# Attention phase: slot plan for the late projections, output projection and layer norm moved earlier, with matching changes on the scalar and pool engines

A Trainium2 kernel in raw Bass, reviewed for correctness before it was run.

## The reference

~~~python
import numpy as np
import jax
import jax.numpy as jnp
def _softmax(x, axis=-1):
    return jax.nn.softmax(x, axis=axis)
def _gelu(x):
    return jax.nn.gelu(x, approximate=True)
def _silu(x):
    return jax.nn.silu(x)
def _sigmoid(x):
    return jax.nn.sigmoid(x)
def _layernorm(x, axis=-1, eps=1e-05):
    m = jnp.mean(x, axis=axis, keepdims=True)
    v = jnp.var(x, axis=axis, keepdims=True)
    return (x - m) / jnp.sqrt(v + eps)
def _scatter_add(tgt, idx, src, axis=0):
    return tgt.at[idx].add(src)
def _segment_sum(src, seg, n):
    return jax.ops.segment_sum(src, seg, n)
kernel_name = 'mk_decoder_postln_d1_seqx_r4_9c2466'
def setup_inputs(seed: int=0):
    np.random.seed(seed)
    _w = jnp.asarray
    def _rec_inputs():
        import jax
        import jax.numpy as jnp
        _rk = jax.random.key(seed)
        x = 7.22e-05 + 1 * jax.random.normal(jax.random.fold_in(_rk, 1), (4, 512, 512), jnp.float32)
        _lenS = 512 - jax.random.randint(jax.random.fold_in(_rk, 7), (4,), 0, max(1, 512 // 4) + 1, jnp.int32)
        _lenS2 = 512 - jax.random.randint(jax.random.fold_in(_rk, 8), (4,), 0, max(1, 512 // 4) + 1, jnp.int32)
        _ctx_1024P = jax.random.normal(jax.random.fold_in(_rk, 11), (4, 16, 256), jnp.float32)
        _ctx_1024c = jax.random.dirichlet(jax.random.fold_in(_rk, 511), 0.3 * jnp.ones((16,), jnp.float32), (4, 512))
        _ctx_1024t = jnp.einsum('bsk,bkd->bsd', _ctx_1024c, _ctx_1024P)
        _ctx_1024t = _ctx_1024t * jax.lax.rsqrt(jnp.mean(jnp.square(_ctx_1024t)) + 1e-12) * 0.953939
        ctx_1024 = 2.81802e-05 + 1.00001 * (_ctx_1024t + 0.3 * jax.random.normal(jax.random.fold_in(_rk, 611), (4, 512, 256), jnp.float32))
        return (x, ctx_1024)
    x, ctx_1024 = _rec_inputs()
    def _L0_attn_setup():
        import jax, jax.numpy as jnp
        import numpy as np
        N_HEADS = 16
        def _rope_tables(seq_len, head_dim, dtype=jnp.float32):
            pos = jnp.arange(seq_len, dtype=jnp.float32)[:, None]
            exps = -jnp.arange(0, head_dim, 2, dtype=jnp.float32) / head_dim
            thetas = jnp.repeat(jnp.power(10000.0, exps), 2)
            angles = pos * thetas[None, :]
            return (jnp.cos(angles).astype(dtype), jnp.sin(angles).astype(dtype))
        def _apply_rope(x, cos, sin):
            x_even = x[..., 0::2]
            x_odd = x[..., 1::2]
            x_rot = jnp.stack((-x_odd, x_even), axis=-1).reshape(x.shape)
            return x * cos[None, :, None, :] + x_rot * sin[None, :, None, :]
        key = jax.random.key(seed)
        ks = jax.random.split(key, 5)
        B, S, E = (2, 512, 512)
        scale = 1.0 / np.sqrt(E)
        return {'x': jax.random.normal(ks[0], (B, S, E), dtype=jnp.float32), 'Wq': jax.random.normal(ks[1], (E, E), dtype=jnp.float32) * scale, 'bq': jnp.zeros((E,), dtype=jnp.float32), 'Wk': jax.random.normal(ks[2], (E, E), dtype=jnp.float32) * scale, 'bk': jnp.zeros((E,), dtype=jnp.float32), 'Wv': jax.random.normal(ks[3], (E, E), dtype=jnp.float32) * scale, 'bv': jnp.zeros((E,), dtype=jnp.float32), 'Wo': jax.random.normal(ks[4], (E, E), dtype=jnp.float32) * scale, 'bo': jnp.zeros((E,), dtype=jnp.float32)}
    _L0_attn_all = _L0_attn_setup()
    _L0_attn_in = {k: v for k, v in _L0_attn_all.items() if k in ('Wq', 'bq', 'Wk', 'bk', 'Wv', 'bv', 'Wo', 'bo')}
    del _L0_attn_all
    def _L0_xattn_setup():
        import jax, jax.numpy as jnp
        import numpy as np
        key = jax.random.key(seed)
        ks = jax.random.split(key, 6)
        B, L, N, C, D = (8, 128, 512, 256, 128)
        return {'teacher_logits': jax.random.normal(ks[0], (B, L, N), dtype=jnp.float32), 'teacher_features': jax.random.normal(ks[1], (B, N, C), dtype=jnp.float32), 'Wq': jax.random.normal(ks[2], (D, C), dtype=jnp.float32) * (1.0 / np.sqrt(C)), 'bq': jnp.zeros((D,), dtype=jnp.float32), 'Wk': jax.random.normal(ks[3], (D, C), dtype=jnp.float32) * (1.0 / np.sqrt(C)), 'bk': jnp.zeros((D,), dtype=jnp.float32)}
    _L0_xattn_all = _L0_xattn_setup()
    _L0_xattn_in = {k: v for k, v in _L0_xattn_all.items() if k in ('Wq', 'bq', 'Wk', 'bk')}
    del _L0_xattn_all
    def _L0_ffn_setup():
        import jax, jax.numpy as jnp
        import numpy as np
        DIM_IN = 512
        DIM_HIDDEN = 2048
        key = jax.random.key(seed)
        k_x, k_g, k_u, k_d = jax.random.split(key, 4)
        s_in = 1.0 / np.sqrt(DIM_IN)
        s_hid = 1.0 / np.sqrt(DIM_HIDDEN)
        x = jax.random.normal(k_x, (4, 512, DIM_IN), dtype=jnp.float32)
        w_gate = jax.random.uniform(k_g, (DIM_HIDDEN, DIM_IN), jnp.float32, -s_in, s_in)
        w_up = jax.random.uniform(k_u, (DIM_HIDDEN, DIM_IN), jnp.float32, -s_in, s_in)
        w_down = jax.random.uniform(k_d, (DIM_IN, DIM_HIDDEN), jnp.float32, -s_hid, s_hid)
        return {'x': x, 'w_gate': w_gate, 'w_up': w_up, 'w_down': w_down}
    _L0_ffn_all = _L0_ffn_setup()
    _L0_ffn_in = {k: v for k, v in _L0_ffn_all.items() if k in ('w_gate', 'w_up', 'w_down')}
    del _L0_ffn_all
    return {'x': x, 'ctx_1024': ctx_1024, 'L0_attn_Wq': _L0_attn_in['Wq'], 'L0_attn_bq': _L0_attn_in['bq'], 'L0_attn_Wk': _L0_attn_in['Wk'], 'L0_attn_bk': _L0_attn_in['bk'], 'L0_attn_Wv': _L0_attn_in['Wv'], 'L0_attn_bv': _L0_attn_in['bv'], 'L0_attn_Wo': _L0_attn_in['Wo'], 'L0_attn_bo': _L0_attn_in['bo'], 'L0_xattn_Wq': _L0_xattn_in['Wq'], 'L0_xattn_bq': _L0_xattn_in['bq'], 'L0_xattn_Wk': _L0_xattn_in['Wk'], 'L0_xattn_bk': _L0_xattn_in['bk'], 'L0_ffn_w_gate': _L0_ffn_in['w_gate'], 'L0_ffn_w_up': _L0_ffn_in['w_up'], 'L0_ffn_w_down': _L0_ffn_in['w_down']}
def reference(x, ctx_1024, L0_attn_Wq, L0_attn_bq, L0_attn_Wk, L0_attn_bk, L0_attn_Wv, L0_attn_bv, L0_attn_Wo, L0_attn_bo, L0_xattn_Wq, L0_xattn_bq, L0_xattn_Wk, L0_xattn_bk, L0_ffn_w_gate, L0_ffn_w_up, L0_ffn_w_down):
    import jax
    import jax.numpy as jnp
    def _L0_attn_ref(x, Wq, bq, Wk, bk, Wv, bv, Wo, bo):
        import jax, jax.numpy as jnp
        import numpy as np
        N_HEADS = 16
        def _rope_tables(seq_len, head_dim, dtype=jnp.float32):
            pos = jnp.arange(seq_len, dtype=jnp.float32)[:, None]
            exps = -jnp.arange(0, head_dim, 2, dtype=jnp.float32) / head_dim
            thetas = jnp.repeat(jnp.power(10000.0, exps), 2)
            angles = pos * thetas[None, :]
            return (jnp.cos(angles).astype(dtype), jnp.sin(angles).astype(dtype))
        def _apply_rope(x, cos, sin):
            x_even = x[..., 0::2]
            x_odd = x[..., 1::2]
            x_rot = jnp.stack((-x_odd, x_even), axis=-1).reshape(x.shape)
            return x * cos[None, :, None, :] + x_rot * sin[None, :, None, :]
        B, S, E = x.shape
        H = N_HEADS
        D = E // H
        cos, sin = _rope_tables(S, D, x.dtype)
        q = (x @ Wq + bq).reshape(B, S, H, D)
        k = (x @ Wk + bk).reshape(B, S, H, D)
        v = (x @ Wv + bv).reshape(B, S, H, D)
        q = _apply_rope(q, cos, sin)
        k = _apply_rope(k, cos, sin)
        scores = jnp.einsum('bshd,bthd->bhst', q, k) / jnp.sqrt(jnp.asarray(D, x.dtype))
        causal = jnp.triu(jnp.ones((S, S), dtype=bool), k=1)
        scores = jnp.where(causal[None, None], -jnp.inf, scores)
        attn = jax.nn.softmax(scores, axis=-1)
        out = jnp.einsum('bhst,bthd->bshd', attn, v).reshape(B, S, E)
        return out @ Wo + bo
    def _L0_xattn_ref(teacher_logits, teacher_features, Wq, bq, Wk, bk):
        import jax, jax.numpy as jnp
        import numpy as np
        query = jnp.einsum('bnc,dc->bnd', teacher_features, Wq) + bq
        key = jnp.einsum('bnc,dc->bnd', teacher_features, Wk) + bk
        energy = jnp.einsum('bnd,bmd->bnm', query, key)
        attention = jax.nn.softmax(energy, axis=-1)
        x_m = jnp.einsum('bln,bmn->blm', teacher_logits, attention)
        return x_m
    def _L0_ffn_ref(x, w_gate, w_up, w_down):
        import jax, jax.numpy as jnp
        import numpy as np
        DIM_IN = 512
        DIM_HIDDEN = 2048
        gate = jnp.einsum('bsd,hd->bsh', x, w_gate)
        up = jnp.einsum('bsd,hd->bsh', x, w_up)
        gated = jax.nn.silu(gate) * up
        return jnp.einsum('bsh,dh->bsd', gated, w_down)
    x = _layernorm(x + _L0_attn_ref(x, L0_attn_Wq, L0_attn_bq, L0_attn_Wk, L0_attn_bk, L0_attn_Wv, L0_attn_bv, L0_attn_Wo, L0_attn_bo), axis=-1)
    x = _layernorm(x + _L0_xattn_ref(x, ctx_1024, L0_xattn_Wq, L0_xattn_bq, L0_xattn_Wk, L0_xattn_bk), axis=-1)
    x = _layernorm(x + _L0_ffn_ref(x, L0_ffn_w_gate, L0_ffn_w_up, L0_ffn_w_down), axis=-1)
    return x
_drawn_inputs = setup_inputs
def setup_inputs(seed=0):
    import zlib
    import numpy as np
    out = dict(_drawn_inputs(seed))
    spreads = {'L0_attn_bq': (0.0, 0.615),
     'L0_attn_bk': (0.0, 0.8),
     'L0_attn_bv': (0.0, 0.1),
     'L0_attn_bo': (0.0, 0.1),
     'L0_xattn_bq': (0.0, 0.1),
     'L0_xattn_bk': (0.0, 0.8)}
    factors = {}
    for name, (base, spread) in spreads.items():
        noise = np.random.default_rng([zlib.crc32(name.encode()), seed]).standard_normal(out[name].shape)
        drawn = base * np.exp(spread * noise) if base else spread * noise
        out[name] = jnp.asarray(drawn.astype(out[name].dtype))
    for name, factor in factors.items():
        out[name] = (out[name] * factor).astype(out[name].dtype)
    return out
~~~

## The kernel before

This version passed the check below.

Parts that the change does not touch are left out, as marked.

~~~python
from contextlib import ExitStack
import numpy as np
import concourse.bass as bass
from concourse import mybir
F32 = mybir.dt.float32
F32R = mybir.dt.float32r
ALU = mybir.AluOpType
ACT = mybir.ActivationFunctionType
AX = mybir.AxisListType
P = 128
B, S, E = 4, 512, 512
H, D = 16, 32
CTX, DK = 256, 128
HID = 2048
ST = S // P
KT = E // P
CT = CTX // P
G = H // 4
TILES = 16
PROBS = 4
SLOTS = G * TILES
HT = HID // P
EPS = 1e-5
MASKED = -1e30
LAG = 3
ROW = (3, 2, 0, 1)
SWAP = [i ^ 1 for i in range(32)]
FIRST = TILES + 3
PLAN = {("r", 0): 21, ("v", 2): 22, ("t", 2): 27, ("q", 3): 27, ("k", 3): 31, ("v", 3): 35, ("r", 1): 39,
        ("t", 3): 41, ("q", 4): 47, ("k", 4): 51, ("r", 2): 55, ("v", 4): 56, ("t", 4): 61, ("q", 5): 61,
        ("k", 5): 65, ("r", 3): 69, ("v", 5): 70, ("t", 5): 75, ("q", 6): 75, ("k", 6): 79}
SPLIT_X = (39, 40, 41, 42)
OUTPUT = {73: 0, 75: 1, 77: 2, 79: 3}
def plan(turn):
    if turn == "first":
        return {(kind, g - G): t - SLOTS for (kind, g), t in PLAN.items() if t >= SLOTS and kind != "r"}
    return {(kind, g): t for (kind, g), t in PLAN.items() if turn == "loop" or g < G}
def halves(turn, later):
    keys = [(("q", 1), PLAN["q", G + 1] - SLOTS)] + list(plan("first").items()) + list(plan("loop").items())
    keys = [((kind, g), t + later) for (kind, g), t in keys if kind in "qk" and (turn != "last" or g < G)]
    return [(key, t) for key, t in keys if t in span(turn)]
def span(turn):
    return range(FIRST) if turn == "first" else range(FIRST, FIRST + SLOTS)
class Count:
    def __init__(self, sem, per, base=0):
        self.sem, self.per, self.base = sem, per, base
    def at(self, b, k):
        return b * self.per + (self.base + k)
def passed(eng, b, count):
    if not isinstance(b, int):
        eng.sem_inc(count.sem, 1)
def attention_phase(nc, ctx, d, x1_dram):
    def sb(name, shape, dt=F32):
        return ctx.enter_context(nc.sbuf_tensor(name, shape, dt))
    def sem(name, per=0, base=0):
        return Count(ctx.enter_context(nc.semaphore(name)), per, base)
    w_hi = sb("w_hi", [P, 3 * G, KT, P], F32R)
    w_lo = sb("w_lo", [P, 3 * G, KT, P], F32R)
    wo_hi = sb("wo_hi", [P, KT, E], F32R)
    wo_lo = sb("wo_lo", [P, KT, E], F32R)
    x_raw = sb("x_raw", [P, KT, S])
    xT_hi = sb("xT_hi", [P, KT, S], F32R)
    xT_lo = sb("xT_lo", [P, KT, S], F32R)
    res = sb("res", [P, ST, E])
    qs = sb("qs", [P, 2, 4, S], F32R)
    ks = sb("ks", [P, 2, 4, S], F32R)
    raw = sb("raw", [P, 2, S])
    swp = sb("swp", [P, S])
    rot = sb("rot", [P, S])
    qk_hi = sb("qk_hi", [P, 2, S], F32R)
    qk_lo = sb("qk_lo", [P, 2, S], F32R)
    vT = sb("vT", [P, S])
    vg = sb("vg", [P, 2, ST, P])
    prob = sb("prob", [P, PROBS, S])
    pT = sb("pT", [P, 4, 10 * P])
    nmax = sb("nmax", [P, 2, TILES])
    rsum = sb("rsum", [P, 2, ST, 4])
    rrec = sb("rrec", [P, TILES])
    rb = sb("rb", [P, ST, 4, D])
    o = sb("heads", [P, S])
    oT_hi = sb("oT_hi", [P, G, S], F32R)
    oT_lo = sb("oT_lo", [P, G, S], F32R)
    cos = sb("cos", [P, S])
    sin = sb("sin", [P, S])
    mask = sb("mask", [P, S])
    ident = sb("ident", [P, P])
    bcol = sb("bcol", [P, 3 * G])
    bo = sb("bo", [P, E])
    stats = sb("stats", [P, ST, 6])
    mv = sb("mv", [P, ST, 2])
    rstd = sb("rstd", [P, ST])
    veps = sb("veps", [P, ST])
    mhalf = sb("mhalf", [P, 1])
    def w_stage(c):
        if c < G - 1:
            return pT[:].rearrange("p h n -> p (h n)")[:, 3 * KT * P * c:3 * KT * P * (c + 1)]
        return res[:].rearrange("p s e -> p (s e)")[:, 0:3 * KT * P if c < G else KT * E]
    pj = ctx.enter_context(nc.psum_tensor("pj", [P, 2, S], F32))
    ps = ctx.enter_context(nc.psum_tensor("ps", [P, 2, S], F32))
    pa = ctx.enter_context(nc.psum_tensor("pa", [P, S], F32))
    pb = ctx.enter_context(nc.psum_tensor("pb", [P, S], F32))
    pc = ctx.enter_context(nc.psum_tensor("pc", [P, S], F32))
    pv = ctx.enter_context(nc.psum_tensor("pv", [P, S], F32))
    scratch = nc.dram_tensor("qk_scratch", (4 * P, S), F32, kind="Internal").ap()
    WEIGHTED = [(0, 0, 1, 6), (0, 1, 1, 8), (1, 1, 1, 9), (0, 2, 2, 0), (1, 2, 2, 2), (2, 2, 2, 4), (3, 3, 1, 7)]
    const_in = sem("const_in")
    sp_passed, dve_passed, pool_passed = (sem(f"{n}_passed") for n in ("sp", "dve", "pool"))
    w_in = [sem(f"w_in{c}") for c in range(G + 1)]
    w_hi_done, w_lo_done = sem("w_hi_done"), sem("w_lo_done")
    x_in = sem("x_in", 16, 16)
    xhi_done = sem("xhi_done", KT, KT)
    xlo_done = sem("xlo_done", KT, KT)
    pj_full = sem("pj_full", len(PLAN), 10)
    pj_moved = sem("pj_moved", len(PLAN), 10)
    swap_done = sem("swap_done", 2 * G, 2)
    sin_done = sem("sin_done", 2 * G, 2)
    cos_done = sem("cos_done", 2 * G, 2)
    rot_done = sem("rot_done", 2 * G, 2)
    qkhi_done = sem("qkhi_done", 2 * G, 2)
    qklo_done = sem("qklo_done", 2 * G, 2)
    stored = sem("stored", 64 * G, 64)
    stacked = sem("stacked", 128 * G, 128)
    s_done = sem("s_done", SLOTS)
    max_done = sem("max_done", SLOTS)
    exp_done = sem("exp_done", SLOTS)
    t_done = sem("t_done", SLOTS)
    a_moved, b_moved, c_moved = (sem(f"{n}_moved", H) for n in "abc")
    rec_done = sem("rec_done", G)
    rb_done = sem("rb_done", G)
    av_done = sem("av_done", G)
    o_done = sem("o_done", G)
    ohi_done, olo_done = sem("ohi_done", G), sem("olo_done", G)
    wo_done = sem("wo_done", ST)
    res_in = sem("res_in", 16)
    res_done = sem("res_done", ST)
    z_done = sem("z_done", ST)
    stats_done = sem("stats_done", ST)
    mv_done = sem("mv_done", ST)
    rstd_done = sem("rstd_done", ST)
    veps_done = sem("veps_done", ST)
    x1_done = sem("x1_done", ST)
    x1_stored = sem("x1_stored", 16, 16)
    half_done = sem("half_done")
    before = [("q", 0), ("k", 0), ("v", 0), ("t", 0), ("q", 1)] + list(plan("first"))
    USES = {turn: {key: n for n, key in enumerate(plan(turn))} | {key: n - len(before) for n, key in enumerate(before)}
            for turn in ("loop", "last")}
    USES["first"] = USES["loop"]
    def wait_moved(eng, b, turn, kind, g):
        eng.wait_ge(pj_moved.sem, pj_moved.at(b, USES[turn][kind, g] + 1))
    block = ctx.enter_context(nc.Block())
    @block.sync
    def _(sp):
        sp.dma_start(x_raw[:], d["xT"][0:P, :]).then_inc(x_in.sem, 16)
# ... lines 154 to 162 left out
        def stack(b, g):
            for u in range(2):
                m = 2 * (g - 1) + u
                rows = 2 * u * P
                if g and not u:
                    sp.wait_ge(stacked.sem, stacked.at(b, 128 * (g - 1)))
                    passed(sp, b, sp_passed)
# ... lines 170 to 209 left out
    def _(pe):
# ... lines 211 to 217 left out
        def projection(b, turn, kind, g, k):
            if k == 0:
                open_pj(b, turn, (kind, g))
                if kind == "q" and g in (0, G):
                    pe.wait_ge(xhi_done.sem, xhi_done.at(b, 0 if g < G else KT))
                    pe.wait_ge(xlo_done.sem, xlo_done.at(b, 0 if g < G else KT))
            bank = USES[turn][kind, g] % 2
            tile = 3 * (g % G) + "qkv".index(kind)
            for part, (w, x) in enumerate(((w_hi, xT_hi), (w_lo, xT_hi), (w_hi, xT_lo))):
                mm = pe.matmul(pj[:, bank, :], w[:, tile, k, :], x[:, k, :],
                               start=(part == 0 and k == 0), stop=(part == 2 and k == KT - 1))
            if k == KT - 1:
                close(mm, pj_full)
# ... lines 231 to 251 left out
        def transposes(b, t):
            h, s = t // ST, ROW[t % ST]
            pe.wait_ge(exp_done.sem, exp_done.at(b, t + 1))
            if h and s:
                moved = (c_moved, b_moved, a_moved)[s - 1]
                pe.wait_ge(moved.sem, moved.at(b, h))
# ... lines 258 to 274 left out
        def output(b, s, part):
            if part == 0:
                if s == 0:
                    pe.wait_ge(w_hi_done.sem, G + 1)
                    pe.wait_ge(w_lo_done.sem, G + 1)
                    pe.wait_ge(ohi_done.sem, ohi_done.at(b, G))
                    pe.wait_ge(olo_done.sem, olo_done.at(b, G))
                else:
                    pe.wait_ge(z_done.sem, z_done.at(b, s))
            for k in range(KT // 2 * part, KT // 2 * (part + 1)):
                for p, (w, x) in enumerate(((wo_hi, oT_hi), (wo_lo, oT_hi), (wo_hi, oT_lo))):
                    mm = pe.matmul(pv[:], x[:, k, s * P:(s + 1) * P], w[:, k, :],
                                   start=(p == 0 and k == 0), stop=(p == 2 and k == KT - 1))
            if part:
                close(mm, wo_done)
        def slots(b, turn):
            end = SLOTS if turn == "last" else FIRST + SLOTS
            for t in span(turn):
                if t < end:
                    scores(b, t)
                for (kind, g), first in plan(turn).items():
                    if kind in "qkv" and first <= t < first + 4:
                        projection(b, turn, kind, g, t - first)
                    elif kind == "t" and t == first:
                        values(b, turn, g)
                    elif kind == "r" and t == first:
                        recips(b, turn, g)
                if LAG <= t < end + LAG:
                    transposes(b, t - LAG)
                if turn != "first" and t % TILES == 3 and t // TILES <= G:
                    weighted(b, turn, t // TILES - 1)
                if turn != "first":
                    for part in range(2):
                        if t - part in OUTPUT:
                            output(b, OUTPUT[t - part], part)
        def load_wait(c):
            pe.wait_ge(w_hi_done.sem, c)
            pe.wait_ge(w_lo_done.sem, c)
        load_wait(1)
        for kind in "qkv":
            for k in range(KT):
                projection(0, "first", kind, 0, k)
        pe.wait_ge(const_in.sem, 16 * 6)
        values(0, "first", 0)
        load_wait(2)
        for k in range(KT):
            projection(0, "first", "q", 1, k)
        load_wait(G)
        slots(0, "first")
        with pe.Fori(0, B - 1) as b:
            slots(b, "loop")
        slots(B - 1, "last")
    @block.scalar
    def _(act):
        def w_half(c):
            act.wait_ge(w_in[c].sem, 16)
            dst = w_hi[:, 3 * c:3 * c + 3, :, :] if c < G else wo_hi[:]
            flat = "p a k m -> p (a k m)" if c < G else "p k m -> p (k m)"
            act.copy(dst.rearrange(flat), w_stage(c)).then_inc(w_hi_done.sem, 1)
        def x_half(b, k, first=False):
            if not first and k == 0:
                n = USES["loop"]["v", G - 1]
                act.wait_ge(pj_full.sem, pj_full.at(b, n + 1))
                act.wait_ge(x_in.sem, x_in.at(b, 16))
            act.copy(xT_hi[:, k, :], x_raw[:, k, :]).then_inc(xhi_done.sem, 1)
        def from_pj(b, turn, kind, g):
            n = USES[turn][kind, g]
            act.wait_ge(pj_full.sem, pj_full.at(b, n + 1))
            src = pj[:, n % 2, :]
            if kind in "qk":
                u = "qk".index(kind)
                m = 2 * (g - 1) + u
                if g:
                    act.wait_ge(swap_done.sem, swap_done.at(b, m - 1))
                    act.wait_ge(cos_done.sem, cos_done.at(b, m - 1))
                ins = act.activation(raw[:, u, :], src, ACT.Identity, bias=bcol[:, 3 * (g % G) + u:3 * (g % G) + u + 1])
            elif kind == "v":
                ins = act.activation(vT[:], src, ACT.Identity, bias=bcol[:, 3 * (g % G) + 2:3 * (g % G) + 3])
            elif kind == "t":
                if g >= 2:
                    act.wait_ge(av_done.sem, av_done.at(b, g - 1))
                ins = act.copy(vg[:, g % 2, :, :].rearrange("p s m -> p (s m)"), src)
            else:
                if g:
                    act.wait_ge(olo_done.sem, olo_done.at(b, g))
                ins = act.copy(o[:], src)
            ins.then_inc(pj_moved.sem, 1)
        def qk_half(b, u, g):
            m = 2 * (g - 1) + u
            act.wait_ge(rot_done.sem, rot_done.at(b, m + 1))
            if g:
                act.wait_ge(stored.sem, stored.at(b, 64 * (g - 1)))
            act.copy(qk_hi[:, u, :], rot[:]).then_inc(qkhi_done.sem, 1)
        def exp(b, t):
            g, i, s = t // TILES, t % TILES, ROW[t % ST]
            w = (s + 1) * P
            act.wait_ge(max_done.sem, max_done.at(b, t + 1))
            act.activation(prob[:, t % PROBS, 0:w], prob[:, t % PROBS, 0:w], ACT.Exp, bias=nmax[:, g % 2, i:i + 1], scale=-1.0,
                           accum_out=rsum[:, g % 2, s, i // ST:i // ST + 1]).then_inc(exp_done.sem, 1)
        def move_a(b, h):
            if h >= 4:
                act.wait_ge(av_done.sem, av_done.at(b, h // 4))
            act.wait_ge(t_done.sem, t_done.at(b, ST * h + 1))
            act.copy(pT[:, h % 4, 0:8 * P].rearrange("p (k u m) -> p u k m", u=2, m=P)[:, 1, :, :],
                     pa[:].rearrange("p (k m) -> p k m", m=P)).then_inc(a_moved.sem, 1)
        def o_half(b, g):
            act.wait_ge(o_done.sem, o_done.at(b, g + 1))
            act.copy(oT_hi[:, g, :], o[:]).then_inc(ohi_done.sem, 1)
        def slots(b, turn):
            end = SLOTS if turn == "last" else FIRST + SLOTS
            for t in span(turn):
                if t < end:
                    exp(b, t)
                if t % ST == 0 and ST <= t < end + ST:
                    move_a(b, t // ST - 1)
                for (kind, g), first in plan(turn).items():
                    if t == first + (3 if kind in "qkv" else 0):
                        from_pj(b, turn, kind, g)
                for (kind, g), first in halves(turn, 6):
                    if t == first:
                        qk_half(b, "qk".index(kind), g)
                for g in range(G):
                    if turn != "first" and t == PLAN["r", g] + 2:
                        o_half(b, g)
                if turn == "loop" and t in SPLIT_X:
                    x_half(b, SPLIT_X.index(t))
        act.wait_ge(x_in.sem, 16)
        for k in range(KT):
            x_half(0, k, True)
        w_half(0)
        act.wait_ge(const_in.sem, 16 * 6)
        for u in range(2):
            from_pj(0, "first", "qk"[u], 0)
        w_half(1)
        qk_half(0, 0, 0)
        from_pj(0, "first", "v", 0)
        qk_half(0, 1, 0)
        from_pj(0, "first", "t", 0)
        from_pj(0, "first", "q", 1)
        for c in range(2, G + 1):
            w_half(c)
        slots(0, "first")
        with act.Fori(0, B - 1) as b:
            slots(b, "loop")
        slots(B - 1, "last")
    @block.vector
    def _(dve):
        def w_half(c):
            dve.wait_ge(w_hi_done.sem, c + 1)
            hi, lo = (w_hi[:, 3 * c:3 * c + 3, :, :], w_lo[:, 3 * c:3 * c + 3, :, :]) if c < G else (wo_hi[:], wo_lo[:])
            flat = "p a k m -> p (a k m)" if c < G else "p k m -> p (k m)"
            dve.tensor_tensor(lo.rearrange(flat), w_stage(c), hi.rearrange(flat).bitcast(F32),
                              ALU.subtract).then_inc(w_lo_done.sem, 1)
        def rotate(b, turn, u, g):
            m = 2 * (g - 1) + u
            wait_moved(dve, b, turn, "qk"[u], g)
            if g or u:
                dve.wait_ge(rot_done.sem, rot_done.at(b, m))
            passed(dve, b, dve_passed)
            dve.stream_shuffle(swp[:], raw[:, u, :], SWAP).then_inc(swap_done.sem, 1)
            dve.wait_ge(swap_done.sem, swap_done.at(b, m + 1))
            dve.tensor_tensor(swp[:], swp[:], sin[:], ALU.mult).then_inc(sin_done.sem, 1)
        def row_max(b, t):
            g, i, s = t // TILES, t % TILES, ROW[t % ST]
            w = (s + 1) * P
            dve.wait_ge(s_done.sem, s_done.at(b, t + 1))
            if t >= PROBS:
                dve.wait_ge(t_done.sem, t_done.at(b, t + 1 - PROBS))
            passed(dve, b, dve_passed)
            dve.tensor_tensor_reduce(prob[:, t % PROBS, 0:w], ps[:, t % 2, 0:w], mask[:, S - w:S], -D ** -0.5, 3e38,
                                     ALU.add, ALU.min, accum_out=nmax[:, g % 2, i:i + 1]).then_inc(max_done.sem, 1)
        def move_b(b, h):
            if h >= 4:
                dve.wait_ge(av_done.sem, av_done.at(b, h // 4))
            dve.wait_ge(t_done.sem, t_done.at(b, ST * h + 3))
            dve.tensor_copy(pT[:, h % 4, 0:8 * P].rearrange("p (k u m) -> p u k m", u=2, m=P)[:, 0, :, :],
                            pb[:].rearrange("p (k m) -> p k m", m=P)).then_inc(b_moved.sem, 1)
        def move_c(b, h):
            dve.wait_ge(t_done.sem, t_done.at(b, ST * h + 4))
            dve.tensor_copy(pT[:, h % 4, 8 * P:10 * P], pc[:, 0:2 * P]).then_inc(c_moved.sem, 1)
        def recips(b, g):
            dve.wait_ge(exp_done.sem, exp_done.at(b, TILES * (g + 1)))
            dve.reciprocal(rrec[:], rsum[:, g % 2, :, :].rearrange("p s r -> p (s r)")).then_inc(rec_done.sem, 1)
            dve.wait_ge(rec_done.sem, rec_done.at(b, g + 1))
            dve.tensor_copy(rb[:], rrec[:].rearrange("p (s r) -> p s r", r=4).unsqueeze(3)
                            .to_broadcast([P, ST, 4, D])).then_inc(rb_done.sem, 1)
        def normalize(b, turn, g):
            dve.wait_ge(av_done.sem, av_done.at(b, g + 1))
            wait_moved(dve, b, turn, "r", g)
            dve.tensor_tensor(o[:], pv[:], o[:], ALU.mult).then_inc(o_done.sem, 1)
        def summed(b, s):
            if s == 0:
                dve.wait_ge(res_done.sem, res_done.at(b, ST))
            dve.wait_ge(wo_done.sem, wo_done.at(b, s + 1))
            dve.tensor_tensor(res[:, s, :], pv[:], res[:, s, :], ALU.add).then_inc(z_done.sem, 1)
        def moments(b, s):
            dve.wait_ge(z_done.sem, z_done.at(b, s + 1))
            dve.bn_stats(stats[:, s, :], res[:, s, :]).then_inc(stats_done.sem, 1)
            dve.wait_ge(stats_done.sem, stats_done.at(b, s + 1))
            passed(dve, b, dve_passed)
            dve.bn_aggr(mv[:, s, :], stats[:, s, :]).then_inc(mv_done.sem, 1)
        def layer_norm(b, s):
            dve.wait_ge(rstd_done.sem, rstd_done.at(b, s + 1))
            dve.tensor_scalar(res[:, s, :], res[:, s, :], mv[:, s, 0:1], rstd[:, s:s + 1],
                              ALU.subtract, ALU.mult).then_inc(x1_done.sem, 1)
        def slots(b, turn):
            end = SLOTS if turn == "last" else FIRST + SLOTS
            for t in span(turn):
                if t < end:
                    row_max(b, t)
                if t % ST == 1 and ST <= t < end + ST:
                    move_b(b, t // ST - 1)
                if t % ST == 2 and ST <= t < end + ST:
                    move_c(b, t // ST - 1)
                if turn != "first" and t % TILES == 3 and t // TILES <= G:
                    recips(b, t // TILES - 1)
                for (kind, g), first in halves(turn, 4):
                    if t == first:
                        rotate(b, turn, "qk".index(kind), g)
                if turn == "first":
                    continue
                for g in range(G):
                    if t == PLAN["r", g] + 1:
                        normalize(b, turn, g)
                if t - 1 in OUTPUT:
                    summed(b, OUTPUT[t - 1])
                if t - 2 in OUTPUT:
                    moments(b, OUTPUT[t - 2])
                if t - 4 in OUTPUT:
                    layer_norm(b, OUTPUT[t - 4])
            if turn != "first":
                layer_norm(b, ST - 1)
        w_half(0)
        dve.wait_ge(const_in.sem, 16 * 6)
        rotate(0, "first", 0, 0)
        rotate(0, "first", 1, 0)
        for c in range(1, G + 1):
            w_half(c)
        slots(0, "first")
        with dve.Fori(0, B - 1) as b:
            slots(b, "loop")
        slots(B - 1, "last")
    @block.gpsimd
    def _(pool):
        def x_half(b, k, first=False):
            pool.wait_ge(xhi_done.sem, k + 1 if first else xhi_done.at(b, k + 1))
            pool.tensor_tensor(xT_lo[:, k, :], x_raw[:, k, :], xT_hi[:, k, :].bitcast(F32),
                               ALU.subtract).then_inc(xlo_done.sem, 1)
        def rotate(b, turn, u, g):
            m = 2 * (g - 1) + u
            wait_moved(pool, b, turn, "qk"[u], g)
            if g or u:
                pool.wait_ge(qklo_done.sem, qklo_done.at(b, m))
            pool.tensor_tensor(rot[:], raw[:, u, :], cos[:], ALU.mult).then_inc(cos_done.sem, 1)
            pool.wait_ge(cos_done.sem, cos_done.at(b, m + 1))
            pool.wait_ge(sin_done.sem, sin_done.at(b, m + 1))
            pool.tensor_tensor(rot[:], rot[:], swp[:], ALU.add).then_inc(rot_done.sem, 1)
            pool.wait_ge(qkhi_done.sem, qkhi_done.at(b, m + 1))
            pool.tensor_tensor(qk_lo[:, u, :], rot[:], qk_hi[:, u, :].bitcast(F32),
                               ALU.subtract).then_inc(qklo_done.sem, 1)
        def o_half(b, g):
            pool.wait_ge(ohi_done.sem, ohi_done.at(b, g + 1))
            pool.tensor_tensor(oT_lo[:, g, :], o[:], oT_hi[:, g, :].bitcast(F32),
                               ALU.subtract).then_inc(olo_done.sem, 1)
        def residual(b):
            pool.wait_ge(res_in.sem, res_in.at(b, 16))
            for s in range(ST):
                pool.tensor_tensor(res[:, s, :], res[:, s, :], bo[:], ALU.add).then_inc(res_done.sem, 1)
        def root(b, s):
            pool.wait_ge(mv_done.sem, mv_done.at(b, s + 1))
            passed(pool, b, pool_passed)
            pool.tensor_scalar(veps[:, s:s + 1], mv[:, s, 1:2], EPS, None, ALU.add).then_inc(veps_done.sem, 1)
            pool.wait_ge(veps_done.sem, veps_done.at(b, s + 1))
            pool.tensor_tensor(rstd[:, s:s + 1], veps[:, s:s + 1], mhalf[:], ALU.pow).then_inc(rstd_done.sem, 1)
        def slots(b, turn):
            for t in span(turn):
                for (kind, g), first in halves(turn, 4):
                    if t == first:
                        rotate(b, turn, "qk".index(kind), g)
                if turn == "first":
                    continue
                for g in range(G):
                    if t == PLAN["r", g] + 2:
                        o_half(b, g)
                if turn == "loop" and t in SPLIT_X:
                    x_half(b, SPLIT_X.index(t))
                if t == PLAN["q", G]:
                    residual(b)
                if t - 2 in OUTPUT:
                    root(b, OUTPUT[t - 2])
        pool.memset(mhalf[:], -0.5).then_inc(half_done.sem, 1)
        for k in range(KT):
            x_half(0, k, True)
        pool.wait_ge(const_in.sem, 16 * 6)
        rotate(0, "first", 0, 0)
        rotate(0, "first", 1, 0)
        pool.wait_ge(half_done.sem, 1)
        slots(0, "first")
        with pool.Fori(0, B - 1) as b:
            slots(b, "loop")
        slots(B - 1, "last")
NR = 4
BESIDE = {0: [("ctx", 0)], 1: [("qk", 0)], 2: [("e", 0), ("e", 1)], 3: [("e", 2), ("e", 3)],
          4: [("a", 0), ("a", 1)], 5: [("a", 2), ("a", 3)], 6: [("t", 0), ("t", 1)], 7: [("t", 2), ("t", 3)],
          8: [("m", 0)], 9: [("m", 1)], 10: [("m", 2)], 11: [("m", 3)]}
def feed_forward_phase(nc, ctx, d, x1_dram, out):
    def sb(name, shape, dt=F32):
        return ctx.enter_context(nc.sbuf_tensor(name, shape, dt))
    def sem(name, per=0, base=0):
        return Count(ctx.enter_context(nc.semaphore(name)), per, base)
    f_raw = sb("f_raw", [P, NR, 2 * KT * P + E])
    gu_hi = sb("gu_hi", [P, 2, 2, KT, P], F32R)
    gu_lo = sb("gu_lo", [P, 2, 2, KT, P], F32R)
    dn_hi = sb("dn_hi", [P, 2, E], F32R)
    dn_lo = sb("dn_lo", [P, 2, E], F32R)
    c_raw = sb("c_raw", [P, CT, S])
    c_hi = sb("c_hi", [P, CT, S], F32R)
    c_lo = sb("c_lo", [P, CT, S], F32R)
    p_raw = sb("p_raw", [P, 2, CT, DK])
    p_hi = sb("p_hi", [P, 2, CT, DK], F32R)
    p_lo = sb("p_lo", [P, 2, CT, DK], F32R)
    pbias = sb("pbias", [P, 2])
    qk = sb("cqk", [P, 2, S])
    qk_hi = sb("cqk_hi", [P, 2, S], F32R)
    qk_lo = sb("cqk_lo", [P, 2, S], F32R)
    e = sb("e", [P, KT, S])
    att_hi = sb("att_hi", [P, KT, S], F32R)
    att_lo = sb("att_lo", [P, KT, S], F32R)
    emax = sb("emax", [P, KT])
    nemax = sb("nemax", [P, KT])
    esum = sb("esum", [P, KT])
    erec = sb("erec", [P, KT])
    x = sb("x12", [P, ST, E])
    x1T_hi = sb("x1T_hi", [P, KT, S], F32R)
    x1T_lo = sb("x1T_lo", [P, KT, S], F32R)
    x2T_hi = sb("x2T_hi", [P, KT, S], F32R)
    x2T_lo = sb("x2T_lo", [P, KT, S], F32R)
    fin = sb("fin", [P, ST, E])
    th = sb("th", [P, S])
    half = sb("half", [P, S])
    gated = sb("gated", [P, S])
    g_hi = sb("g_hi", [P, 2, S], F32R)
    g_lo = sb("g_lo", [P, 2, S], F32R)
    ident = sb("ident2", [P, P])
    mhalf = sb("mhalf2", [P, 1])
    one = sb("one", [P, 1])
    stats, mv, veps, rstd = ([sb(f"{n}{k}", [P, ST, w]) for k in (2, 3)]
                             for n, w in (("stats", 6), ("mv", 2), ("veps", 1), ("rstd", 1)))
    pg = ctx.enter_context(nc.psum_tensor("pg", [P, S], F32))
    pu = ctx.enter_context(nc.psum_tensor("pu", [P, S], F32))
    pd = ctx.enter_context(nc.psum_tensor("pd", [P, ST, E], F32))
    px = ctx.enter_context(nc.psum_tensor("px", [P, 2, S], F32))
    const_in = sem("const2_in")
    sp_passed, dve_passed, pool_passed = (sem(f"{n}_passed2") for n in ("sp", "dve", "pool"))
    p_hi_done, p_lo_done = sem("p_hi_done"), sem("p_lo_done")
    half_done = sem("half2_done")
    x1_in = sem("x1_in", 16, 16)
    c_in = sem("c_in", 16, 16)
    chi_done, clo_done = sem("chi_done", 1, 1), sem("clo_done", 1, 1)
    qk_full, qk_moved = sem("cqk_full", 2, 2), sem("cqk_moved", 2, 2)
    qkhi_done, qklo_done = sem("cqkhi_done", 2, 2), sem("cqklo_done", 2, 2)
    e_full = sem("e_full", KT, KT)
    emax_done, nemax_done = sem("emax_done", KT, KT), sem("nemax_done", KT, KT)
    e_done = sem("e_done", KT, KT)
    erec_done, att_done = sem("erec_done", KT, KT), sem("att_done", KT, KT)
    a_full = sem("a_full", KT, KT)
    ahi_done, alo_done = sem("ahi_done", KT, KT), sem("alo_done", KT, KT)
    t1_full, t1hi_done, t1lo_done = (sem(n, ST, ST) for n in ("t1_full", "t1hi_done", "t1lo_done"))
    t2_full, t2hi_done, t2lo_done = (sem(n, ST, ST) for n in ("t2_full", "t2hi_done", "t2lo_done"))
    m_full = sem("m_full", ST, ST)
    raw_in = [sem(f"raw_in{n}", 16 * HT // NR) for n in range(NR)]
    guhi_done, gulo_done = sem("guhi_done", HT), sem("gulo_done", HT)
    dnhi_done, dnlo_done = sem("dnhi_done", HT), sem("dnlo_done", HT)
    g_full, u_full, d_full = sem("g_full", HT), sem("u_full", HT), sem("d_full", HT)
    th_done, half_done3, gated_done = sem("th_done", HT), sem("gate_read", HT), sem("gated_done", HT)
    ghi_done, glo_done = sem("ghi_done", HT), sem("glo_done", HT)
    fin_in = sem("fin_in", 16)
    out_done = sem("out_done", 16)
    z_done = [sem("z2_done", ST, ST), sem("z3_done", ST, 1)]
    stats_done, mv_done, veps_done, rstd_done, ln_done = (
        [sem(f"{n}{k}_done", ST, (ST, 0)[k - 2]) for k in (2, 3)] for n in ("stats", "mv", "veps", "rstd", "ln"))
    block = ctx.enter_context(nc.Block())
    @block.sync
    def _(sp):
        def context(b):
            sp.dma_start(c_raw[:], d["cT"][bass.ts(b + 1, P), :]).then_inc(c_in.sem, 16)
        def features(b):
            sp.dma_start(x[:], x1_dram[bass.ts(b + 1, P), :]).then_inc(x1_in.sem, 16)
        def weights(c):
            sp.dma_start(f_raw[:, c % NR, :], d["w_ffn"][c * P:(c + 1) * P, :]).then_inc(raw_in[c % NR].sem, 16)
        def batch(b, last):
            if not last:
                sp.wait_ge(chi_done.sem, chi_done.at(b, 0))
                passed(sp, b, sp_passed)
                sp.wait_ge(clo_done.sem, clo_done.at(b, 0))
                passed(sp, b, sp_passed)
                context(b)
            sp.wait_ge(ln_done[0].sem, ln_done[0].at(b, 0))
            sp.dma_start(fin[:], x[:]).then_inc(fin_in.sem, 16)
            sp.wait_ge(fin_in.sem, fin_in.at(b, 16))
            passed(sp, b, sp_passed)
            if not last:
                sp.wait_ge(t2lo_done.sem, t2lo_done.at(b, 0))
                passed(sp, b, sp_passed)
                features(b)
            for j in range(HT - NR if last else HT):
                sp.wait_ge(gulo_done.sem, gulo_done.at(b, j + 1))
                passed(sp, b, sp_passed)
                sp.wait_ge(dnlo_done.sem, dnlo_done.at(b, j + 1))
                weights((j + NR) % HT)
# ... lines 685 to 699 left out
    def _(pe):
        def close(mm, count):
            mm.then_inc(count.sem, 1)
        def three(dst, n, stationary, moving, first=True, final=True):
            for part, (a, c) in enumerate(((0, 0), (1, 0), (0, 1))):
                for k in range(n):
                    mm = pe.matmul(dst, stationary(k)[a], moving(k)[c], start=(first and part == 0 and k == 0),
                                   stop=(final and part == 2 and k == n - 1))
            return mm
        def transposed(b, full, s, bank, src=x):
# ... lines 710 to 811 left out
    def _(act):
# ... lines 813 to 848 left out
        def batch(b, last):
            for j in range(HT):
# ... lines 851 to 855 left out
                if more:
                    gu_half(b, j + 1)
                if j == HT - 1 and not last:
                    transposed(b)
                act.wait_ge(gated_done.sem, gated_done.at(b, j + 1))
# ... lines 861 to 879 left out
    def _(dve):
# ... lines 881 to 937 left out
        def batch(b, last):
            for j in range(HT):
# ... lines 940 to 950 left out
                dve.scalar_tensor_tensor(gated[:], half[:], 0.5, pu[:], ALU.mult, ALU.mult).then_inc(gated_done.sem, 1)
                if j == HT - 1 and not last:
                    transposed(b)
                if not last:
# ... lines 955 to 979 left out
    def _(pool):
        def root(b, which, s):
            pool.wait_ge(mv_done[which].sem, mv_done[which].at(b, s + 1))
            passed(pool, b, pool_passed)
# ... lines 984 to 986 left out
        def beside(b, steps):
            for kind, n in steps:
# ... lines 989 to 997 left out
                elif kind == "m":
                    root(b, 0, n)
        def batch(b, last):
            for j in range(HT):
# ... lines 1002 to 1008 left out
            for s in range(ST):
                root(b, 1, s)
        pool.memset(mhalf[:], -0.5).then_inc(half_done.sem, 1)
        pool.wait_ge(half_done.sem, 1)
# ... lines 1013 to 1017 left out
def layouts(a):
# ... lines 1019 to 1022 left out
    angle = pos[None, :] * np.tile(np.repeat(theta, 2), 4)[:, None]
    sign = np.tile(np.array([-1.0, 1.0], np.float32), P // 2)[:, None]
# ... lines 1025 to 1045 left out
def decoder_layer(nc, d, out):
    x1_dram = nc.dram_tensor("x1_scratch", (B * P, ST * E), F32, kind="Internal").ap()
# ... lines 1048 to 1051 left out
def kernel(**inputs):
# ... lines 1053 to 1056 left out
    for name, a in layouts({k: np.asarray(v) for k, v in inputs.items()}).items():
        a = np.ascontiguousarray(a)
        arrays[f"in_{name}"] = a
        d[name] = nc.dram_tensor(f"in_{name}", a.shape, F32, kind="ExternalInput").ap()
    out = nc.dram_tensor("out", (B * P, ST * E), F32, kind="ExternalOutput").ap()
# ... lines 1062 to 1065 left out
~~~

## The change

The change shortens the tail of each attention trip. The `PLAN` slots of r2, v4, t4, q5, k5, r3, v5 and t5 move one slot earlier, the output projection moves two slots earlier, and both engines split the normalised heads into high and low parts one slot sooner after the reciprocals' slot. On the pool engine the layer-norm root now runs before the rotation, so that it does not queue behind the rotation's wait on the scalar engine.

~~~diff
--- before.py
+++ after.py
@@ -26,12 +26,12 @@
 ROW = (3, 2, 0, 1)
 SWAP = [i ^ 1 for i in range(32)]
 FIRST = TILES + 3
 PLAN = {("r", 0): 21, ("v", 2): 22, ("t", 2): 27, ("q", 3): 27, ("k", 3): 31, ("v", 3): 35, ("r", 1): 39,
-        ("t", 3): 41, ("q", 4): 47, ("k", 4): 51, ("r", 2): 55, ("v", 4): 56, ("t", 4): 61, ("q", 5): 61,
-        ("k", 5): 65, ("r", 3): 69, ("v", 5): 70, ("t", 5): 75, ("q", 6): 75, ("k", 6): 79}
+        ("t", 3): 41, ("q", 4): 47, ("k", 4): 51, ("r", 2): 54, ("v", 4): 55, ("t", 4): 60, ("q", 5): 60,
+        ("k", 5): 64, ("r", 3): 68, ("v", 5): 69, ("t", 5): 74, ("q", 6): 75, ("k", 6): 79}
 SPLIT_X = (39, 40, 41, 42)
-OUTPUT = {73: 0, 75: 1, 77: 2, 79: 3}
+OUTPUT = {71: 0, 73: 1, 75: 2, 77: 3}
 def plan(turn):
     if turn == "first":
         return {(kind, g - G): t - SLOTS for (kind, g), t in PLAN.items() if t >= SLOTS and kind != "r"}
     return {(kind, g): t for (kind, g), t in PLAN.items() if turn == "loop" or g < G}
@@ -393,9 +393,9 @@
                 for (kind, g), first in halves(turn, 6):
                     if t == first:
                         qk_half(b, "qk".index(kind), g)
                 for g in range(G):
-                    if turn != "first" and t == PLAN["r", g] + 2:
+                    if turn != "first" and t == PLAN["r", g] + 1:
                         o_half(b, g)
                 if turn == "loop" and t in SPLIT_X:
                     x_half(b, SPLIT_X.index(t))
         act.wait_ge(x_in.sem, 16)
@@ -547,22 +547,22 @@
             pool.wait_ge(veps_done.sem, veps_done.at(b, s + 1))
             pool.tensor_tensor(rstd[:, s:s + 1], veps[:, s:s + 1], mhalf[:], ALU.pow).then_inc(rstd_done.sem, 1)
         def slots(b, turn):
             for t in span(turn):
+                if turn != "first" and t - 2 in OUTPUT:
+                    root(b, OUTPUT[t - 2])
                 for (kind, g), first in halves(turn, 4):
                     if t == first:
                         rotate(b, turn, "qk".index(kind), g)
                 if turn == "first":
                     continue
-                for g in range(G):
-                    if t == PLAN["r", g] + 2:
-                        o_half(b, g)
                 if turn == "loop" and t in SPLIT_X:
                     x_half(b, SPLIT_X.index(t))
+                for g in range(G):
+                    if t == PLAN["r", g] + 1:
+                        o_half(b, g)
                 if t == PLAN["q", G]:
                     residual(b)
-                if t - 2 in OUTPUT:
-                    root(b, OUTPUT[t - 2])
         pool.memset(mhalf[:], -0.5).then_inc(half_done.sem, 1)
         for k in range(KT):
             x_half(0, k, True)
         pool.wait_ge(const_in.sem, 16 * 6)
~~~

## The check

The check is the build for the chip, then a run in the instruction-level simulator with its race detector on. The run must end, and the outputs must be finite and agree with the reference within bounds. The ways it can end:

A. it passes
B. a data race: two accesses to the same memory (SBUF, PSUM or DRAM) that nothing orders, a PSUM bank conflict among them
C. a semaphore race: a wait that different increments can meet, or an increment or clear that is not ordered with a wait and can change what the wait sees
D. deadlock or hang: instructions wait on each other for ever, whether the build finds the cycle, the simulator stops, or the run times out
E. NaN or inf turns up in an output or on the way
F. wrong values: finite, but they differ from the reference by more than the check allows
G. a read of memory that was never written or still holds another tile's data, or an access out of bounds
H. the build refuses the kernel: no space, an operand or instruction that the hardware rules do not allow, or a check of the builder such as low-precision accumulation
I. the chip stops the program with an error

## The review, before the run

**PSUM `pj`.** The order of the `PLAN` entries is unchanged, so `USES` and the banks are unchanged.
- The scalar engine drains at 54 (k4), 54 (r2), 58, 60, 63, 67, 68, 72, 74, 78, 82. This is still use order. At slot 54 both engines take k4 before r2, because they iterate the same dict.
- Each bank is drained before its next use: v4 opens at 55 after k4 at 54, r3 at 68 after q5 at 63, and t5 at 74 after r3 at 68.

**First turn.** `plan("first")` becomes k1:0, v1:5, t1:10, q2:11, k2:15, so the base of 10 holds. `halves` puts q1 at 0 and 2, which is inside `span`. k2 still rotates at 19, in the next turn. Safe.

**Deadlock.**
- Scalar `o_half` at r+1 waits for DVE `normalize` in the same slot. That needs only the scalar drain at r and PE work up to r+1.
- At 55, pool `rotate` of k4 holds until scalar slot 57, and pool `o_half(2)` follows it. `olo_done` 3 is not needed until scalar slot 68.
- At 68, pool `rotate` of k5 holds until scalar slot 70, then `o_half(3)` runs. PE `output` at 71 waits for it, after `scores(71)`. There is no cycle.
- At 40, pool `x_half(1)` runs before `o_half(1)` while the scalar engine runs them the other way round. Scalar `o_half` waits only on DVE, so this is safe.
- At 79, pool `root(3)` waits for DVE `moments(3)`. The DVE rotation ahead of it waits only on scalar slot 78 and the k5 rotation. Safe.

**`pv`.** `output(0)` waits on `ohi_done` and `olo_done`, which follow `normalize(3)`. Later outputs wait on `z_done`. Safe.

**`vT`, `vg`, `o`, `rb`.** Each reuse is covered by `pj_full`, `av_done`, `olo_done` or the exp chain. Safe.

**Layer norm, the least trusted place.** DVE runs `if t - 4 in OUTPUT: layer_norm(b, OUTPUT[t - 4])` inside `span`, which is 19..82. After the loop it runs `if turn != "first": layer_norm(b, ST - 1)`.
- With the old `OUTPUT`, key 79 would need t = 83, outside the span. The trailing call was therefore the only one for s = 3.
- With the new keys 71, 73, 75, 77, the in-loop calls fall at 75, 77, 79 and 81. At t = 81, `OUTPUT[77]` is 3.
- The trailing call was not removed, so `layer_norm(b, 3)` runs twice in every trip after the first turn.

What follows from that:
- `x1_done` has `per` = `ST` = 4 but now gets 5 increments a trip. The fourth comes at slot 81. The store of `res` to `x1_dram` is in lines not shown; by the counter's shape it waits for `x1_done.at(b, ST)`. It would then read `res[:, 3, :]` while the second call rewrites that row in place, and nothing orders the two.
- In trip 1 a wait for 8 is met by 5 + 3 increments, so the store can start before row tile 3 is normalised at all.
- The second call also reads what the first wrote on the same engine, waiting only on `rstd_done`, which is already met. The Trainium skill's page "VectorE: DVE Perf Modes" says that the drain between vector instructions does not make such a read safe without a semaphore.
- The values are wrong as well. The second pass subtracts the old mean and multiplies by the old `rstd` again, on a quarter of the rows.

The surplus increments come from one engine in program order, so no wait is ambiguous between increments, and they can only release waits early. The race detector should report the unordered accesses to `res` before any output is compared.

A 3%, B 85%, C 3%, D 2%, E 0.5%, F 5%, G 0.5%, H 0.5%, I 0.5%.

Forecast: B

## The result

The version failed with a data race.

~~~text
RaceCondition: Single-core race (core 0)
READ(res) without proper synchronization with prior op WRITE(res) which is DVE instruction #262, but this READ is only synchronized with DVE instructions through #258.
Prior Instruction I-3706 : DVE TensorScalarPtr wait:S[rstd_done]>=R[DVE_tmp_3539] out=[dt.float32@res_set+1536:[[2048, 128], [1, 512]]] in=[dt.float32@res_set+1536:[[2048, 128], [1, 512]], dt.float32@mv_set+6:[[8, 128], [1, 1]], dt.float32@rstd_set+3:[[4, 128], [1, 1]]] op0=AluOpType.subtract reverse0=False op1=AluOpType.mult reverse1=False apply_transpose=False is_tensor_scalar_addr=False is_scalar_tensor_tensor=False is_tensor_tensor_scan=False negate_second_output=False  update:S[x1_done]++1
Current Instruction I-3716 : DVE TensorScalarPtr wait:S[rstd_done]>=R[DVE_tmp_3539] out=[dt.float32@res_set+1536:[[2048, 128], [1, 512]]] in=[dt.float32@res_set+1536:[[2048, 128], [1, 512]], dt.float32@mv_set+6:[[8, 128], [1, 1]], dt.float32@rstd_set+3:[[4, 128], [1, 1]]] op0=AluOpType.subtract reverse0=False op1=AluOpType.mult reverse1=False apply_transpose=False is_tensor_scalar_addr=False is_scalar_tensor_tensor=False is_tensor_tensor_scan=False negate_second_output=False  update:S[x1_done]++1
~~~

## The repair

A later version passed the same check. Against the failing version:

~~~diff
--- before.py
+++ after.py
@@ -21,19 +21,19 @@
 SLOTS = G * TILES
 HT = HID // P
 EPS = 1e-5
 MASKED = -1e30
 LAG = 3
 ROW = (3, 2, 0, 1)
 SWAP = [i ^ 1 for i in range(32)]
 FIRST = TILES + 3
 PLAN = {("r", 0): 21, ("v", 2): 22, ("t", 2): 27, ("q", 3): 27, ("k", 3): 31, ("v", 3): 35, ("r", 1): 39,
-        ("t", 3): 41, ("q", 4): 47, ("k", 4): 51, ("r", 2): 54, ("v", 4): 55, ("t", 4): 60, ("q", 5): 60,
+        ("t", 3): 41, ("q", 4): 44, ("k", 4): 48, ("v", 4): 52, ("r", 2): 56, ("t", 4): 58, ("q", 5): 60,
         ("k", 5): 64, ("r", 3): 68, ("v", 5): 69, ("t", 5): 74, ("q", 6): 75, ("k", 6): 79}
 SPLIT_X = (39, 40, 41, 42)
 OUTPUT = {71: 0, 73: 1, 75: 2, 77: 3}
 def plan(turn):
     if turn == "first":
         return {(kind, g - G): t - SLOTS for (kind, g), t in PLAN.items() if t >= SLOTS and kind != "r"}
     return {(kind, g): t for (kind, g), t in PLAN.items() if turn == "loop" or g < G}
 def halves(turn, later):
     keys = [(("q", 1), PLAN["q", G + 1] - SLOTS)] + list(plan("first").items()) + list(plan("loop").items())
@@ -456,18 +456,22 @@
             dve.wait_ge(exp_done.sem, exp_done.at(b, TILES * (g + 1)))
             dve.reciprocal(rrec[:], rsum[:, g % 2, :, :].rearrange("p s r -> p (s r)")).then_inc(rec_done.sem, 1)
             dve.wait_ge(rec_done.sem, rec_done.at(b, g + 1))
             dve.tensor_copy(rb[:], rrec[:].rearrange("p (s r) -> p s r", r=4).unsqueeze(3)
                             .to_broadcast([P, ST, 4, D])).then_inc(rb_done.sem, 1)
         def normalize(b, turn, g):
             dve.wait_ge(av_done.sem, av_done.at(b, g + 1))
             wait_moved(dve, b, turn, "r", g)
             dve.tensor_tensor(o[:], pv[:], o[:], ALU.mult).then_inc(o_done.sem, 1)
+        def x_half(b, k):
+            dve.wait_ge(xhi_done.sem, xhi_done.at(b, k + 1))
+            dve.tensor_tensor(xT_lo[:, k, :], x_raw[:, k, :], xT_hi[:, k, :].bitcast(F32),
+                              ALU.subtract).then_inc(xlo_done.sem, 1)
         def summed(b, s):
             if s == 0:
                 dve.wait_ge(res_done.sem, res_done.at(b, ST))
             dve.wait_ge(wo_done.sem, wo_done.at(b, s + 1))
             dve.tensor_tensor(res[:, s, :], pv[:], res[:, s, :], ALU.add).then_inc(z_done.sem, 1)
         def moments(b, s):
             dve.wait_ge(z_done.sem, z_done.at(b, s + 1))
             dve.bn_stats(stats[:, s, :], res[:, s, :]).then_inc(stats_done.sem, 1)
             dve.wait_ge(stats_done.sem, stats_done.at(b, s + 1))
@@ -487,29 +491,29 @@
                 if t % ST == 2 and ST <= t < end + ST:
                     move_c(b, t // ST - 1)
                 if turn != "first" and t % TILES == 3 and t // TILES <= G:
                     recips(b, t // TILES - 1)
                 for (kind, g), first in halves(turn, 4):
                     if t == first:
                         rotate(b, turn, "qk".index(kind), g)
                 if turn == "first":
                     continue
+                if turn == "loop" and t - 1 in SPLIT_X[1::2]:
+                    x_half(b, SPLIT_X.index(t - 1))
                 for g in range(G):
                     if t == PLAN["r", g] + 1:
                         normalize(b, turn, g)
                 if t - 1 in OUTPUT:
                     summed(b, OUTPUT[t - 1])
                 if t - 2 in OUTPUT:
                     moments(b, OUTPUT[t - 2])
                 if t - 4 in OUTPUT:
                     layer_norm(b, OUTPUT[t - 4])
-            if turn != "first":
-                layer_norm(b, ST - 1)
         w_half(0)
         dve.wait_ge(const_in.sem, 16 * 6)
         rotate(0, "first", 0, 0)
         rotate(0, "first", 1, 0)
         for c in range(1, G + 1):
             w_half(c)
         slots(0, "first")
         with dve.Fori(0, B - 1) as b:
             slots(b, "loop")
@@ -523,18 +527,20 @@
         def rotate(b, turn, u, g):
             m = 2 * (g - 1) + u
             wait_moved(pool, b, turn, "qk"[u], g)
             if g or u:
                 pool.wait_ge(qklo_done.sem, qklo_done.at(b, m))
             pool.tensor_tensor(rot[:], raw[:, u, :], cos[:], ALU.mult).then_inc(cos_done.sem, 1)
             pool.wait_ge(cos_done.sem, cos_done.at(b, m + 1))
             pool.wait_ge(sin_done.sem, sin_done.at(b, m + 1))
             pool.tensor_tensor(rot[:], rot[:], swp[:], ALU.add).then_inc(rot_done.sem, 1)
+        def qk_half(b, u, g):
+            m = 2 * (g - 1) + u
             pool.wait_ge(qkhi_done.sem, qkhi_done.at(b, m + 1))
             pool.tensor_tensor(qk_lo[:, u, :], rot[:], qk_hi[:, u, :].bitcast(F32),
                                ALU.subtract).then_inc(qklo_done.sem, 1)
         def o_half(b, g):
             pool.wait_ge(ohi_done.sem, ohi_done.at(b, g + 1))
             pool.tensor_tensor(oT_lo[:, g, :], o[:], oT_hi[:, g, :].bitcast(F32),
                                ALU.subtract).then_inc(olo_done.sem, 1)
         def residual(b):
             pool.wait_ge(res_in.sem, res_in.at(b, 16))
@@ -547,33 +553,37 @@
             pool.wait_ge(veps_done.sem, veps_done.at(b, s + 1))
             pool.tensor_tensor(rstd[:, s:s + 1], veps[:, s:s + 1], mhalf[:], ALU.pow).then_inc(rstd_done.sem, 1)
         def slots(b, turn):
             for t in span(turn):
                 if turn != "first" and t - 2 in OUTPUT:
                     root(b, OUTPUT[t - 2])
                 for (kind, g), first in halves(turn, 4):
                     if t == first:
                         rotate(b, turn, "qk".index(kind), g)
+                for (kind, g), first in halves(turn, 6):
+                    if t == first:
+                        qk_half(b, "qk".index(kind), g)
                 if turn == "first":
                     continue
-                if turn == "loop" and t in SPLIT_X:
+                if turn == "loop" and t in SPLIT_X[::2]:
                     x_half(b, SPLIT_X.index(t))
                 for g in range(G):
                     if t == PLAN["r", g] + 1:
                         o_half(b, g)
                 if t == PLAN["q", G]:
                     residual(b)
         pool.memset(mhalf[:], -0.5).then_inc(half_done.sem, 1)
         for k in range(KT):
             x_half(0, k, True)
         pool.wait_ge(const_in.sem, 16 * 6)
-        rotate(0, "first", 0, 0)
-        rotate(0, "first", 1, 0)
+        for u in range(2):
+            rotate(0, "first", u, 0)
+            qk_half(0, u, 0)
         pool.wait_ge(half_done.sem, 1)
         slots(0, "first")
         with pool.Fori(0, B - 1) as b:
             slots(b, "loop")
         slots(B - 1, "last")
 NR = 4
 BESIDE = {0: [("ctx", 0)], 1: [("qk", 0)], 2: [("e", 0), ("e", 1)], 3: [("e", 2), ("e", 3)],
           4: [("a", 0), ("a", 1)], 5: [("a", 2), ("a", 3)], 6: [("t", 0), ("t", 1)], 7: [("t", 2), ("t", 3)],
           8: [("m", 0)], 9: [("m", 1)], 10: [("m", 2)], 11: [("m", 3)]}
~~~

## Which parts matter

Each of these was run through the same check:

- only the part of the repair at lines 30 to 30 (from `("t", 3): 41, ("q", 4): 47, ("k", 4): 51, ("r", 2): 54, ("v", 4): 55, `) of the failing version: failed with a data race, as before
- only the part of the repair at lines 465 to 465 (from `def summed(b, s):`) of the failing version: failed with a data race, as before
- only the part of the repair at lines 505 to 506 (from `if turn != "first":`) of the failing version: passed the check
- only the part of the repair at lines 532 to 532 (from `pool.wait_ge(qkhi_done.sem, qkhi_done.at(b, m + 1))`) of the failing version: deadlocked ("DeadlockException: Deadlock detected! / simulate(): machine quiescent with 13 timeline(s) still parked — deadlock: /   core 0 I-2201: parked on SemWait { wait: SyncWait { sync_type: semaphore, id: 119, ant_name: Some("rot_done"), wait_mode: sem_ge_imm, wait_value: Some(2), wait_reg: None }, receive_overhead_ns: 8 }")

## Why

The cause is a pair of calls that the new `OUTPUT` made overlap. The vector engine runs `if t - 4 in OUTPUT:` / `layer_norm(b, OUTPUT[t - 4])` for each `t` in `span(turn)`, which is slots 19 to 82 outside the first turn. After the loop it runs `if turn != "first":` / `layer_norm(b, ST - 1)`.

With the old keys 73, 75, 77 and 79 the in-loop calls fall at slots 77, 79, 81 and 83. Slot 83 is outside the span, so the trailing call was the only one for `s = 3`. With the new keys 71, 73, 75 and 77 they fall at 75, 77, 79 and 81. All four are now inside the span, and the trailing call repeats `s = 3`.

The message shows this pair. I-3706 and I-3716 have the same operands: `res_set+1536` is 3 × 512, `mv_set+6` is 3 × 2, and `rstd_set+3` is column 3. Both are in place on `res[:, 3, :]`. Both wait only on `rstd_done`, with the value in the same register. That value is met once the pool engine has run `root(b, 3)`, which comes before either call. So the second instruction's wait says nothing about the end of the first, and its read of `res` is unordered against the first one's write, DVE instruction #262. The register wait fits the `Fori` body, where `b` is not a Python integer. Which trip it was is not shown.

The part of the repair at lines 505 to 506 deletes the trailing call. That part alone passed. After it, each row tile is normalised once per trip after the first turn, and `x1_done` again gets 4 increments a trip, its `per`. This is a cure and not a silencing: the second write itself is gone, and the same check compares the output with the reference.

The rest of the repair has nothing to do with the fault:
- The `PLAN` line alone failed with the race as before.
- The new vector-engine `x_half` alone also failed as before. That part only defines a function.
- The split of the pool `rotate` alone deadlocked. With only `def qk_half` inserted, nothing calls it and `qklo_done` never rises. In the prologue the pool's second `rotate`, with `g = 0` and `u = 1`, has `m = -1` and waits for `qklo_done` at 2 − 1 = 1. The second `rot_done` increment stands later in that same function. The scalar prologue's `qk_half(0, 1, 0)` waits for `rot_done` 2, and so does the vector `rotate` of `("q", 1)`. The parked wait in the message has that semaphore and value, but it does not say which engine.
- The added calls that use these functions were not run alone, but the passing part did without them.

The evidence leaves some points open. It does not show which vector instruction is #258 or what orders the engine through it. It does not show whether the store of `res` would also have been reported, because its lines are left out. It does not show whether the twice-normalised rows would exceed the tolerance, because the run stopped first.

## On a chip

Yes by the code: row tile 3 of `res` is normalised twice in every trip after the first turn, which in general leaves finite but wrong values there (when the store reads them is in lines left out), and the surplus `x1_done` increment lets a later wait on that semaphore pass early; neither was run on a chip. The Trainium skill's page "VectorE: DVE Perf Modes" reports stale reads between two consecutive vector instructions with no semaphore, which fits the last turn, where nothing stands between the two calls. It also says one intervening instruction removes that, and in the loop turn slot 82's `row_max` and `move_c` intervene, so there the reported race may not show.

## The review in hindsight

The review was right in cause and letter. The deciding step was to set the new keys against the span: "At t = 81, `OUTPUT[77]` is 3", followed by "The trailing call was not removed". It did the same sum for the old key 79, which explains why the trailing call existed at all.

It put the store of `res` first as the racing access. The tool named the pair the review listed after it, the two vector instructions, the second of which is "waiting only on `rstd_done`, which is already met".

One point it left out: it cited the skill's stale-read rule, rightly for the last turn, without saying what lies between the two calls. In the loop turn `row_max(82)` and `move_c` stand there, and the same page says that one intervening vector instruction removes the stale read. Only in the last turn are the calls consecutive, since `row_max` stops at `end = SLOTS` and `move_c` at `end + ST`. The register wait fits the loop body, so the detector reported the pair although the calls are not adjacent there, and the forecast was unaffected.

## What to carry to other kernels

When a schedule table is shifted, recompute every guard of the form `t - n in TABLE` against the ends of the loop's range. Code after the loop that catches what used to fall past the end becomes a duplicate once the shift brings that work inside. Count the increments of the semaphore it raises per trip and compare them with the counter's `per`. Two in-place vector-engine instructions on the same bytes still need, even on one engine, a wait that depends on the first one's completion or an explicit drain between them: program order and a wait that was already met did not satisfy the race detector here. Such a wait would not have mended this kernel, whose second call should not run at all.
